# Mixture of experts, low-rank adapters and gated recurrence over 512 steps

A Trainium2 kernel in raw Bass, and a series of changes to it. Each change is traced through the code, then its result is given.

The kernel runs 32 blocks of 16 time steps, each block holding 128 tokens. In every step the tensor queue forms the reset, update and candidate gate products of a recurrence, the scalar queue applies Tanh, and the vector queue combines them with scans and splits the new state into a main part and a residue. Feed-forward, router, adapter and projection work for neighbouring blocks is slotted into the steps by `filling`, which runs seven steps behind the recurrence. The sync, scalar and Pool queues issue the DMAs, and the Pool queue computes router exponentials and clamps the scale sums from below. Counting semaphores order the queues, for example `r_done`, `z_done`, `st_hi`, `x_in` and `gates_in`.

## The inputs

The reference program's inputs, by name, type and shape:

~~~text
x: float32 [8, 512, 256]
cond_1024: float32 [8, 256]
L0_cond_router_w: float32 [8, 256]
L0_cond_router_t_w: float32 [8, 256]
L0_cond_router_bias: float32 [8]
L0_cond_sw1: float32 [512, 256]
L0_cond_sw3: float32 [512, 256]
L0_cond_sw2: float32 [256, 512]
L0_cond_rw1: float32 [8, 128, 256]
L0_cond_rw2: float32 [8, 256, 128]
L1_cond_W1: float32 [256, 256]
L1_cond_b1: float32 [256]
L1_cond_W2: float32 [256, 256]
L1_cond_b2: float32 [256]
L2_cond_base_up: float32 [256, 256]
L2_cond_base_down: float32 [256, 256]
L2_cond_ln_gamma: float32 [256]
L2_cond_ln_beta: float32 [256]
L2_cond_W1: float32 [256, 256]
L2_cond_bias1: float32 [256]
L2_cond_W2: float32 [256, 8192]
L2_cond_bias2: float32 [8192]
L3_cond_Wxz: float32 [256, 256]
L3_cond_bxz: float32 [256]
L3_cond_Whz: float32 [256, 256]
L3_cond_bhz: float32 [256]
L3_cond_Wxr: float32 [256, 256]
L3_cond_bxr: float32 [256]
L3_cond_Whr: float32 [256, 256]
L3_cond_bhr: float32 [256]
L3_cond_Wxh: float32 [256, 256]
L3_cond_bxh: float32 [256]
L3_cond_Whh: float32 [256, 256]
L3_cond_bhh: float32 [256]
L3_cond_Whq: float32 [256, 256]
L3_cond_bhq: float32 [256]
~~~

## The kernel

This version passes the check below. Parts that the changes do not touch are left out, as marked.

~~~python
from contextlib import ExitStack
import numpy as np
import concourse.bass as bass
from concourse import mybir
ALU = mybir.AluOpType
ACT = mybir.ActivationFunctionType
F32 = mybir.dt.float32
BF16 = mybir.dt.bfloat16
F16 = mybir.dt.float16
U32 = mybir.dt.uint32
AX_X = mybir.AxisListType.X
AX_XY = mybir.AxisListType.XY
P = 128
B, T, D = 8, 512, 256
KC = D // P
TOK = P
STEPS = TOK // B
BLOCKS = T // STEPS
HS = 512
EXPERTS, HR = 8, 128
RANK = 8
BR = B * RANK
ADAPT = 4 * RANK * D
HPARTS = 2
W_TOP, S_TOP = 14, 12
X_TOP, F_TOP = 14, 14
PARTS = ((0, 0), (0, 1), (1, 0))
SW1, SW3, RW1 = 0, HS, 2 * HS
X_RUN = 4 * KC * len(PARTS)
Y_RUN = KC * KC * len(PARTS)
TURN = 7
WARM = 7
WARM_CN, WARM_SHARED, WARM_GATED = 1, 4, 4
GATE_OPS = 13
QUADS = P // 32
EARLY = 12 * B
Z, R, H = range(3)
PAIRS = ((2, 1), (3, 0))
SPAN = 32
EPS_GATE, EPS_LN = 1e-9, 1e-5
LEAST_PEAK = 2.0 ** -40
EXPONENT_BITS = 0x7F800000
def count(m, per, extra=0):
    return m[0] * (2 * per) + ((m[1] + 1) * per + extra)
def pair_count(m, per):
    return m[0] * per + (m[1] // 2 + 1) * per
def step_count(m, s):
    return m[0] * (2 * STEPS) + (m[1] * STEPS + s + 1)
def fitted(m, per=1):
    return (m[1] - 1) * per
def token_start(m):
    return m[0] * (2 * TOK) + m[1] * TOK
def build(nc, a, out, gates_dram):
    with ExitStack() as ctx:
        def sb(name, shape, dt=F32):
            return ctx.enter_context(nc.sbuf_tensor(name, shape, dt))
        def ps(name, shape=(P, 512), dt=F32):
            return ctx.enter_context(nc.psum_tensor(name, list(shape), dt))
        def sem(name):
            return ctx.enter_context(nc.semaphore(name))
# ... lines 61 to 183 left out
        def flat(t):
            return t.rearrange("p k b a -> p (k b a)")
        def before(par, s):
            return (par, s - 1) if s else (1 - par, STEPS - 1)
# ... lines 188 to 249 left out
        def blocks(body):
            for b in range(BLOCKS):
                body((0, b), b % 2, b > 0, b < BLOCKS - 1, b < BLOCKS - 2, b < BLOCKS - 3)
        def filling(m, s):
            b, at = divmod(m[1] * STEPS + s - TURN, STEPS)
            return (0, b), b % 2, at, b > 0, 0 <= b < BLOCKS - 1, b < BLOCKS - 2, b < BLOCKS - 3
        def later(m, d):
            return (m[0], m[1] + d)
        @block.sync
        def _(sp):
            def load_x(m, par):
                at = token_start(m)
                sp.dma_start(xt[:, par], a["xT"][:, :, at:at + TOK]).then_inc(x_in[par], 16)
            def load_aw2(i):
                columns = slice(i * RANK * D, (i + 1) * RANK * D)
                sp.dma_start(aw2[:, :, columns], a["aw2"][:, :, columns]).then_inc(ad2_in[i], 16)
# ... lines 266 to 280 left out
            sp.dma_start(down[:], a["down"]).then_inc(l2_in, 16)
            load_aw2(3)
            load_aw2(0)
            sp.dma_start(up[:], a["up"]).then_inc(up_in, 16)
            sp.dma_start(wx[:, R], a["wx"][R]).then_inc(wxr_in, 16)
            sp.dma_start(wx[:, Z], a["wx"][Z]).then_inc(wxz_in, 16)
            sp.dma_start(wx[:, H], a["wx"][H]).then_inc(wxh_in, 16)
            sp.dma_start(wq[:], a["wq"]).then_inc(wq_in, 16)
            def store(m):
                at = token_start(m)
                sp.wait_ge(out_done, count(m, 1))
                sp.dma_start(out[:, :, at:at + TOK], osb[:]).then_inc(stored, 16)
            def spread_gates(r):
                sp.wait_ge(rows_ready, r)
                sp.wait_ge(gates_in, 16 * (r - 1))
                sp.dma_start(gates_dram, comb_rows[:]).then_inc(comb_out, 16)
                sp.wait_ge(comb_out, 16 * r)
                sp.wait_ge(ge47_done, r)
                sp.wait_ge(ge03_done, r)
                sp.dma_start(gates[:], gates_dram.rearrange("(q e) j -> q e j", q=QUADS)[:, 0:EXPERTS]
                             .partition_broadcast(P)).then_inc(gates_in, 16)
            def body(m, par, has_y, has_l23, has_l0, has_router):
                if m[1] == 0:
                    spread_gates(2)
                if has_router:
                    sp.wait_ge(x1_done, count(later(m, 1), KC))
                    load_x(later(m, 3), 1 - par)
                if has_y:
                    store(later(m, -1))
                if has_router:
                    spread_gates(m[1] + 3)
            blocks(body)
            at = token_start((0, BLOCKS - 1))
            sp.wait_ge(out_done, BLOCKS)
            sp.dma_start(out[:, :, at:at + EARLY], osb[:, :, 0:EARLY]).then_inc(stored, 16)
            sp.wait_ge(out_done, BLOCKS + 1)
# ... lines 317 to 319 left out
        def _(pool):
# ... lines 321 to 325 left out
            def exp_scores(m):
                pool.wait_ge(score_in, count(m, 1))
                pool.tensor_tensor(expn[:], euler[:], score[:], ALU.pow).then_inc(score_exp, 1)
            def fit_sum(m):
                pool.wait_ge(xsum_done, fitted(m))
                pool.tensor_scalar(xsum16[:], xsum[:], LEAST_PEAK, None, ALU.max).then_inc(xsum16_done, 1)
# ... lines 332 to 344 left out
            pool.wait_ge(w_scaled, 6)
            pool.tensor_tensor(whp[:, 1], wrest[:], whp[:, 0], ALU.subtract).then_inc(split_w, 1)
            fit_sum((0, 2))
            pool.wait_ge(scales_done, 2)
            fit_back((0, 2), 0)
            pool.wait_ge(qsum_done, 1)
            pool.tensor_scalar(qsum16[:], qsum[:], LEAST_PEAK, None, ALU.max).then_inc(qsum16_done, 1)
            def body(m, par, has_y, has_l23, has_l0, has_router):
                if has_router:
                    fit_sum(later(m, 3))
                    exp_scores(later(m, 3))
                    fit_back(later(m, 3), 1 - par)
            blocks(body)
        @block.tensor
        def _(pe):
            def mm(o, w, x, start, stop):
                return pe.matmul(o, w, x, start=start, stop=stop, skip_group_check=True)
            def mm_loaded(o, w, x, start, stop):
                return pe.add_instruction(mybir.InstMatmult(
# ... lines 364 to 366 left out
                    outs=[pe.lower_ap(o)]))
            def scores(m, par, slot=0):
                pe.wait_ge(x_in[par], pair_count(m, 16))
                for k in range(KC):
                    i = mm(score_ps[slot], xt[:, par, k], rw[:, k], k == 0, k == KC - 1)
                return i
            def up_chunks(ps_, w, par, chunks, done, last):
                for c in chunks:
                    for k in range(KC):
                        i = mm(ps_[:, c % 4 * TOK:(c % 4 + 1) * TOK], w[:, k, c * P:(c + 1) * P], xt[:, par, k],
                               k == 0, k == KC - 1)
                if last:
                    i.then_inc(done, 1)
            def x_products(m2, par, lo, hi):
                for n in range(lo, hi):
                    run, at = divmod(n, X_RUN)
                    c, at = divmod(at, KC * len(PARTS))
                    k, part = divmod(at, len(PARTS))
                    wpart, xpart = PARTS[part]
                    p_, base, done = ((A1, SW1, a1_done), (A3, SW3, a3_done), (E47, RW1 + HS, ex47_done),
                                      (A1, RW1, ex03_done))[run]
                    if n == 0:
                        if m2[1] == 2:
                            pe.wait_ge(upw_done, 4)
                        pe.wait_ge(xlo_done, fitted(m2))
                    if n == 3 * X_RUN:
                        pe.wait_ge(sa_done, count(m2, 1))
                    i = mm(p_[:, c * TOK:(c + 1) * TOK], upw[:, wpart, k, base + c * P:base + (c + 1) * P],
                           x16[:, par, xpart, k], at == 0, at == KC * len(PARTS) - 1)
                    if n % X_RUN == X_RUN - 1:
                        i.then_inc(done, 1)
                return i
            def sum_x(m, slot=0):
                pe.wait_ge(xsum16_done, fitted(m))
                mm(xsum_ps[slot], ones16[:], xsum16[:], True, True).then_inc(xtot_done, 1)
            def sum_q():
                pe.wait_ge(qsum16_done, 1)
                mm(qsum_ps, ones16[:], qsum16[:], True, True).then_inc(qtot_done, 1)
            def l0_out(half, kind, chunks, start=False, done=None):
                for n, c in enumerate(chunks):
                    w = sw2 if kind == "s" else rw2
                    g = gs[:, c * TOK:(c + 1) * TOK] if kind == "s" else ge[:, c // 4, c % 4 * TOK:(c % 4 + 1) * TOK]
                    i = mm(l0_ps[:, half], w[:, c, half * P:(half + 1) * P], g, start and n == 0, False)
                if done is not None:
                    i.then_inc(done, 1)
            def mid_base(m, halves_=range(KC)):
                for half in halves_:
                    for k in range(KC):
                        if half == 0:
                            pe.wait_ge(x2_done, count(m, KC, k + 1 - KC))
                        mm(mid_ps[:, half], down[:, k, half * P:(half + 1) * P], x2[:, k],
                           half == 0 and k == 0, False)
            def low_in_rank(x, start=False):
                for k in range(KC):
                    i = mm(low_ps, a2b1[:, k], x[:, k], start and k == 0, k == KC - 1)
                return i
            def mid_low(m):
                pe.wait_ge(um_done, count(m, 1))
                for half in range(KC):
                    i = mm(mid_ps[:, half], low[:, 1, half * P:(half + 1) * P], um[:], False, True)
                i.then_inc(mid_done, 1)
            def up_base(m, halves_=range(KC), start=False):
                for half in halves_:
                    for k in range(KC):
                        i = mm(mid_ps[:, half], up[:, k, half * P:(half + 1) * P], g2[:, k],
                           start and half == 0 and k == 0, False)
                return i
            def up_low(m):
                pe.wait_ge(vm_done, count(m, 1))
                for half in range(KC):
                    i = mm(mid_ps[:, half], low[:, 1, half * P:(half + 1) * P], vm[:], False, True)
                i.then_inc(l2_done, 1)
            def project_part(par, lo, hi):
                for n in range(lo, hi):
                    at, k = divmod(n, KC)
                    g, half = (R, Z, H)[at // KC], at % KC
                    o = z_ps[par][:, 0, half] if g == Z else rh_ps[par][:, g - 1, half]
                    i = mm(o, wx[:, g, k, half * P:(half + 1) * P], x3[:, par, k], False, False)
                return i
            def y_products(m, par, lo, hi):
                if m[1] == 0 and lo == 0:
                    pe.wait_ge(wq_low, KC)
# ... lines 449 to 454 left out
                if hi == Y_RUN:
                    i.then_inc(y_done, 1)
            def last_y(lo, hi):
                at = slice(lo * B, hi * B)
                for n, (wpart, spart) in enumerate(((0, 0), (1, 0), (0, 1))):
                    if spart == 1:
                        pe.wait_ge(st_low, STEPS * (BLOCKS - 1) + hi + 1)
                    for half in range(KC):
                        for k in range(KC):
                            i = mm(y_ps[:, half, at].rearrange("p (s b) -> p s b", b=B),
                                   wqp[:, wpart, k, half * P:(half + 1) * P], state[:, 1, lo:hi, k, :, 1 - spart],
                                   n == 0 and half == 0 and k == 0, n == 2 and k == KC - 1)
                i.then_inc(y_done, 1)
            def load_first(g, wpart):
                pe.ldweights(whp[:, wpart, g, 0, 0:P])
            def recur(p_, g, wpart, view, part, last=None, loaded=False):
                for half in range(KC):
                    for k in range(KC):
                        put = mm_loaded if loaded and half == 0 and k == 0 else mm
                        i = put(p_[:, half], whp[:, wpart, g, k, half * P:(half + 1) * P], view[:, k, part], False,
                               last is not None)
                if last is not None:
                    i.then_inc(last, 1)
            def update_gate(par, now, old):
                for wpart in range(HPARTS):
                    for half in range(KC):
                        for k in range(KC):
                            i = mm(z_ps[par][:, :, half, now].rearrange("p a c -> p c a"), whp[:, wpart, Z, k, half * P:(half + 1) * P],
                                   old[:, k], False, wpart == HPARTS - 1)
                return i
            def first_reset_gate():
                pr = rh_ps[0][:, 0, :, 0:B]
                parts = state[:, 1, STEPS - 1].rearrange("p k b a -> p k a b")
                pe.wait_ge(st_hi, 1)
                pe.wait_ge(st_low, 1)
                pe.wait_ge(split_w, 1)
                pe.wait_ge(seeded, 1)
                recur(pr, R, 0, parts, 1)
                recur(pr, R, 1, parts, 1)
                recur(pr, R, 0, parts, 0)
            def first_step():
                experts_03_chunk((0, 1), 1, 0)
                pe.wait_ge(x3_done, 1)
                pe.wait_ge(wx_scaled, 1)
                project_part(0, 0, 4).then_inc(r_done, 1)
                pe.wait_ge(wx_scaled, 2)
                pe.wait_ge(seeded, 2)
                project_part(0, 4, 8)
                update_gate(0, slice(0, B), state[:, 1, STEPS - 1]).then_inc(z_done, 1)
                pe.wait_ge(wx_scaled, 3)
                pe.wait_ge(rg_done, 1)
                project_part(0, 8, 12)
            def step(m, par, s):
                n = step_count(m, s)
                if n == 1:
                    first_step()
                    return
                now = slice(s * B, (s + 1) * B)
                pr = rh_ps[par][:, 0, :, now]
                bp, bs = before(par, s)
                old = state[:, bp, bs]
                parts = old.rearrange("p k b a -> p k a b")
                load_first(R, 0)
                pe.wait_ge(st_hi, n)
                recur(pr, R, 0, parts, 1, loaded=True)
                recur(pr, R, 1, parts, 1)
                load_first(R, 0)
                pe.wait_ge(st_low, n)
                recur(pr, R, 0, parts, 0, r_done, loaded=True)
                update_gate(par, now, old).then_inc(z_done, 1)
            def step_end(m, par, s):
                n = step_count(m, s)
                ph = rh_ps[par][:, 1, :, s * B:(s + 1) * B]
                load_first(H, 0)
                pe.wait_ge(rh_hi, n)
                recur(ph, H, 0, rhp, 0, loaded=True)
                recur(ph, H, 1, rhp, 0)
                load_first(H, 0)
                pe.wait_ge(rh_low, n)
                recur(ph, H, 0, rhp, 1, h_done, loaded=True)
            def set_bits(t):
                return mm(t[:, :], zeros[:, 0:P], zeros[:], True, True)
            def keep_busy(times):
                for n in range(times):
                    mm(A1[:, :], zeros[:, 0:P], zeros[:], True, True)
            def experts_03_chunk(m, par, c):
                if c == 0:
                    pe.wait_ge(sa_done, count(m, 1))
                    pe.wait_ge(xpow_done, 1)
                up_chunks(A1, rw1, par, range(c, c + 1), ex03_done, c == 3)
            def between_z_h(m, par, s, has_y, has_l23, has_l0, has_router):
                m1, m2 = later(m, 1), later(m, 2)
                q = 1 - par
                if has_y and s == 0:
                    y_products(later(m, -1), q, 0, 9)
                if has_l0:
                    if m[1] < 0 and s == 10:
                        experts_03_chunk(m2, par, 2)
                    if m[1] >= 0:
                        for at, lo, hi in ((1, 11, 20), (9, 52, 61), (10, 75, 84)):
                            if s == at:
                                x_products(m2, par, lo, hi)
                    if s == 11:
                        if has_router:
                            pe.wait_ge(xpow_done, fitted(later(m, 3)))
                        pe.wait_ge(gs_done, count(m2, 1))
                        l0_out(0, "s", (0, 1), start=True)
                    if s == 12:
                        l0_out(1, "s", (1, 2))
                    if s == 13:
                        l0_out(0, "r", (6, 7))
                    if s == 14:
                        l0_out(1, "r", (6, 7))
                        pe.wait_ge(ge03_done, count(m2, 1))
                    if s == 15:
                        l0_out(0, "r", (3,))
                        l0_out(1, "r", (0,))
                if has_l23:
                    if s == 2:
                        mid_base(m1, (1,))
                    if s == 3:
                        mid_low(m1)
                    if s == 4:
                        pe.wait_ge(g2_done, count(m1, 1))
                        low_in_rank(g2, start=True)
                    if s == 5:
                        pe.wait_ge(vm_done, count(m1, 1))
                        up_base(m1, (1,))
                    if s == 7:
                        project_part(q, 3, 5)
                    if s == 8:
                        project_part(q, 8, 10)
                if has_router and s == 6:
                    scores(later(m, 3), 1 - par).then_inc(scores_done, 1)
                if m[1] == BLOCKS - 2 and (s in (1, 6) or s > 8) or m[1] == BLOCKS - 1 and s > 0:
                    keep_busy(2)
            def between_steps(m, par, s, has_y, has_l23, has_l0, has_router):
                m1, m2 = later(m, 1), later(m, 2)
                q = 1 - par
                if has_y and s == 0:
                    y_products(later(m, -1), q, 9, Y_RUN)
                if has_l0:
                    if m[1] < 0 and s in (9, 10):
                        experts_03_chunk(m2, par, 2 * (s - 9) + 1)
                    if m[1] >= 0:
                        for at, lo, hi in ((0, 0, 11), (1, 20, 24), (2, 24, 28), (3, 28, 42), (4, 42, 46), (5, 46, 48),
                                           (8, 48, 52), (9, 61, 75), (10, 84, 96)):
                            if s == at:
                                x_products(m2, par, lo, hi)
                    if s == 11:
                        l0_out(0, "s", (2, 3))
                        l0_out(1, "s", (0,))
                    if s == 12:
                        l0_out(1, "s", (3,))
                        pe.wait_ge(ge47_done, count(m2, 1))
                        l0_out(0, "r", (4, 5))
                    if s == 13:
                        l0_out(1, "r", (4, 5))
                    if s == 14:
                        l0_out(0, "r", (0, 1, 2))
                    if s == 15:
                        l0_out(1, "r", (1, 2, 3), done=l0_done)
                        if m[1] < 0:
                            sum_q()
                if has_l23:
                    if s == 1:
                        mid_base(m1, (0,))
                    if s == 2:
                        low_in_rank(x2).then_inc(u_done, 1)
                    if s == 4:
                        up_base(m1, (0,)).then_inc(v_done, 1)
                    if s == 5:
                        up_low(m1)
                    if s == 6:
                        pe.wait_ge(x3_done, count(m1, 1))
                        pe.wait_ge(seeded, 2 * (m1[1] + 1))
                        project_part(q, 0, 3)
                    if s == 7:
                        if has_router:
                            sum_x(later(m, 3))
                        project_part(q, 5, 8)
                    if s == 8:
                        project_part(q, 10, 12)
                if m[1] == BLOCKS - 2 and (s > 8 or s in (3,)) or m[1] == BLOCKS - 1 and s > 0 and s != 5:
                    keep_busy(3)
                if m[1] == BLOCKS - 1 and s == 5:
                    pe.wait_ge(ysb_done, BLOCKS - 1)
                    last_y(0, EARLY // B)
                if m[1] == BLOCKS - 2 and s in (0, 5, 8):
                    keep_busy(1)
            def body(m, par, has_y, has_l23, has_l0, has_router):
                for s in range(STEPS):
                    step(m, par, s)
                    between_z_h(*filling(m, s))
                    step_end(m, par, s)
                    between_steps(*filling(m, s))
            def shared_up(m, par):
                pe.wait_ge(l0w_in, 16)
                up_chunks(A1, sw1, par, range(4), a1_done, True)
            def gated_up(m, par):
                pe.wait_ge(l0w3_in, 16)
                up_chunks(A3, sw3, par, range(4), a3_done, True)
            def experts_47(m, par):
                pe.wait_ge(l0r_in, 16)
                up_chunks(E47, rw1, par, range(4, 8), ex47_done, True)
            def experts_03(m, par):
                pe.wait_ge(sa_done, count(m, 1))
                up_chunks(A1, rw1, par, range(0, 4), ex03_done, True)
# ... lines 663 to 674 left out
            def out_47(m):
                pe.wait_ge(ge47_done, count(m, 1))
                l0_out(0, "r", (4, 5, 6, 7))
                l0_out(1, "r", (4, 5, 6, 7))
            def out_03(m):
                pe.wait_ge(ge03_done, count(m, 1))
                l0_out(0, "r", (0, 1, 2, 3))
                l0_out(1, "r", (0, 1, 2, 3), done=l0_done)
# ... lines 683 to 694 left out
            def warm(times):
                for n in range(times):
                    mm(gate_rh[0][:, :], zeros[:, 0:P], zeros[:], True, True)
# ... lines 698 to 703 left out
            i.then_inc(setup_pe, 1)
            scores(m0, 0).then_inc(scores_done, 1)
            warm(WARM_CN)
            pe.wait_ge(ident_in, 16)
# ... lines 708 to 715 left out
            gated_up(m0, 0)
            scores(m1, 1, 1).then_inc(scores_done, 1)
            pe.wait_ge(l1_in, 16)
            for half in range(KC):
# ... lines 720 to 743 left out
            for k in range(KC):
                i = mm(score_ps[0], xahead[:, k], rw[:, k], k == 0, k == KC - 1)
            i.then_inc(scores_done, 1)
            out_03(m0)
            set_bits(gate_rh[1])
# ... lines 749 to 766 left out
            pe.wait_ge(score_in, 3)
            up_chunks(E47, rw1, 1, range(4, 5), ex47_done, False)
            pe.wait_ge(ready_dve, 4)
            low_in_rank(x2).then_inc(u_done, 1)
            set_bits(gate_rh[0]).then_inc(bits_set, 1)
            up_chunks(E47, rw1, 1, range(5, 6), ex47_done, False)
            pe.wait_ge(sa_done, 2)
            sum_x((0, 2), 1)
            adapt(1, 0)
            up_chunks(E47, rw1, 1, range(6, 8), ex47_done, True)
            pe.wait_ge(low_dve, 2)
            mid_low(m0)
            pe.wait_ge(g2_done, 1)
            pe.wait_ge(gs_done, 2)
            for k in range(KC):
                i = mm(A3[:, 0:TOK], a2b1[:, k], g2[:, k], k == 0, k == KC - 1)
            i.then_inc(v_done, 1)
            adapt(1, 1)
            pe.wait_ge(up_in, 16)
            up_base(m0, start=True)
            pe.wait_ge(vm_done, 1)
            pe.wait_ge(low_dve, 3)
            up_low(m0)
            set_bits(gate_z[0]).then_inc(bits_set, 1)
            first_reset_gate()
            pe.wait_ge(x_in[0], 32)
            blocks(body)
            pe.wait_ge(ysb_done, BLOCKS)
            pe.wait_ge(st_hi, STEPS * BLOCKS + 1)
            last_y(EARLY // B, STEPS)
        @block.scalar
        def _(act):
            def func(o, i, f, **kw):
                return act.activation(o, i, f, **kw)
            def tanh_a1(m, scale=0.5):
                act.wait_ge(a1_done, count(m, 1))
                func(sig1[:], A1[:, :], ACT.Tanh, scale=scale).then_inc(a1_sig, 1)
            def gelu_experts(m, group, p_, ready, done, scale=1.0):
                act.wait_ge(ready, count(m, 1))
                func(pe_e[:, group], p_[:, :], ACT.Gelu, scale=scale).then_inc(done, 1)
            def sum_sizes(m, x):
                func(spent[:], x, ACT.Abs, accum_out=xsum[:]).then_inc(xsum_done, 1)
            def split_x(m, par):
                act.wait_ge(xfit_done, fitted(m))
                func(x16[:, par, 0], xt[:, par], ACT.Copy, scale=xfit[:]).then_inc(xhi_done, 1)
            def out_rows(m, hi=TOK):
                act.wait_ge(y_done, count(m, 1))
                for half in range(KC):
                    i = func(ysb[:, half, 0:hi], y_ps[:, half, 0:hi], ACT.Identity, scale=yscale[:],
                             bias=bq[:, half:half + 1])
                i.then_inc(ysb_done, 1)
            def last_x3():
                act.wait_ge(x3_done, BLOCKS)
                for half in range(KC):
                    i = func(x3b[:, half], x3[:, 1, half, EARLY:TOK], ACT.Identity, bias=bq[:, half:half + 1])
                i.then_inc(x3b_done, 1)
            def gelu_mid(m):
                act.wait_ge(mid_done, count(m, 1))
                func(g2[:], mid_ps, ACT.Gelu).then_inc(g2_done, 1)
            def after(m, par, s, has_y, has_l23, has_l0, has_router):
                m1, m2 = later(m, 1), later(m, 2)
                q = 1 - par
# ... lines 829 to 849 left out
                if has_l0 and m[1] >= 0:
                    if s == 2:
                        act.wait_ge(undo_done, fitted(m2, 3))
                        tanh_a1(m2, undo[:, 1 - q, 0:1])
                    if s == 10:
# ... lines 855 to 859 left out
                if has_router and s == 5:
                    act.wait_ge(x_in[q], pair_count(later(m, 3), 16))
                    sum_sizes(later(m, 3), xt[:, q])
                if has_router and s == 9:
                    split_x(later(m, 3), q)
            def split_q(k):
                if k == 0:
                    act.wait_ge(qfit_done, 2)
                func(wqp[:, 0, k], wq[:, k], ACT.Copy, scale=qfit[:]).then_inc(wq_hi, 1)
            def seed_rh(par):
                func(gate_rh[par][:, :].rearrange("p (a t) -> p a t", a=4), seed[:, 0:2].rearrange("p g k -> p (g k)").unsqueeze(2).to_broadcast([P, 4, TOK]),
                     ACT.Copy).then_inc(seeded, 1)
            def seed_z(par):
                func(gate_z[par][:, :].rearrange("p (a t) -> p a t", a=4), seed[:, 2:4].rearrange("p g k -> p (g k)").unsqueeze(2).to_broadcast([P, 4, TOK]),
                     ACT.Copy).then_inc(seeded, 1)
            tanh_scale = [act.alloc_register(f"tanh_scale{g}") for g in range(3)]
            def body(m, par, has_y, has_l23, has_l0, has_router):
                for s in range(STEPS):
                    n = step_count(m, s)
                    now = slice(s * B, (s + 1) * B)
                    act.wait_ge(r_done, n)
                    func(rg[:], rh_ps[par][:, 0, :, now], ACT.Tanh, scale=tanh_scale[R]).then_inc(rg_done, 1)
                    bp, bs = before(par, s)
                    act.wait_ge(st_all, n)
                    func(halves[:, bp, :, bs * B:(bs + 1) * B], hist[:, bp, bs, :, :, 1], ACT.Copy, scale=0.5).then_inc(half_done, 1)
                    act.wait_ge(zsum_done, n)
                    func(zg[:], zsum[:], ACT.Tanh, scale=tanh_scale[Z]).then_inc(zg_done, 1)
                    act.wait_ge(h_done, n)
                    func(hin[:, :, :, 0], rh_ps[par][:, 1, :, now], ACT.Tanh, scale=tanh_scale[H]).then_inc(ht_done, 1)
                    after(*filling(m, s))
            act.dma_start(rtw[:], a["rtw"]).then_inc(l0_in, 16)
            act.dma_start(rw[:], a["rw"]).then_inc(l0_in, 16)
            act.dma_start(rbias[:], a["rbias"].partition_broadcast(P)).then_inc(const_in, 16)
            act.dma_start(iota[:], a["iota"]).then_inc(const_in, 16)
            act.dma_start(xt[:, 1], a["xT"][:, :, TOK:2 * TOK]).then_inc(x_in[1], 16)
            act.dma_start(lnab[:], a["lnab"]).then_inc(lnab_in, 16)
            act.dma_start(bx[:], a["bx"]).then_inc(bias_in, 16)
            act.dma_start(bh[:], a["bh"]).then_inc(bias_in, 16)
            act.dma_start(bq[:], a["bq"]).then_inc(bq_in, 16)
            act.dma_start(own[:], a["own"]).then_inc(own_in, 16)
            act.dma_start(xahead[:], a["xT"][:, :, 2 * TOK:3 * TOK]).then_inc(ahead_in, 16)
            act.dma_start(abias[:], a["abias"]).then_inc(abias_in, 16)
            m0, m1 = (0, 0), (0, 1)
# ... lines 903 to 906 left out
            gelu_experts(m0, 0, A1, ex03_done, pe03_done)
            act.wait_ge(rows_ready, 1)
            act.dma_start(gates_dram, comb_rows[:]).then_inc(comb_out, 16)
            act.wait_ge(setup_dve, 8)
            func(l1sig[:], l1pre[:], ACT.Tanh, scale=0.5).then_inc(setup_act, 1)
            act.wait_ge(lnab_in, 16)
            act.wait_ge(setup_pe, 5)
            act.wait_ge(zeroed, 1)
            for half in range(KC):
                i = func(ah[:, half, SPAN - B:SPAN], gate_z[0][:, half * B:(half + 1) * B], ACT.Gelu,
                         bias=lnab[:, 2, half:half + 1])
            i.then_inc(setup_act, 1)
            act.wait_ge(x1_done, KC)
            act.dma_start(xt[:, 0], a["xT"][:, :, 2 * TOK:3 * TOK]).then_inc(x_in[0], 16)
            tanh_a1(m1)
            act.wait_ge(scales_done, 1)
            for g in range(3):
                func(wrest[:, g], wh[:, g], ACT.Copy, scale=wscale[:, g:g + 1]).then_inc(w_scaled, 1)
            act.wait_ge(comb_out, 16)
            act.dma_start(gates[:], gates_dram.rearrange("(q e) j -> q e j", q=QUADS)[:, 0:EXPERTS]
                          .partition_broadcast(P)).then_inc(gates_in, 16)
            for g in range(3):
                func(whp[:, 0, g], wh[:, g], ACT.Copy, scale=wscale[:, g:g + 1]).then_inc(w_scaled, 1)
            act.wait_ge(scales_done, 2)
            func(upw[:, 0, :, SW1:SW1 + HS], sw1[:], ACT.Copy, scale=fscale[:]).then_inc(upw_hi, 1)
            func(upw[:, 0, :, SW3:SW3 + HS], sw3[:], ACT.Copy, scale=fscale[:]).then_inc(upw_hi, 1)
            act.wait_ge(ahead_in, 16)
            sum_sizes((0, 2), xahead[:])
            for k in range(KC):
                func(upw[:, 0, k, RW1:], rw1[:, k], ACT.Copy, scale=fscale[:]).then_inc(upw_hi, 1)
            for g in (Z, R, H):
                act.reg_load(tanh_scale[g], unscale[0:1, g:g + 1].bitcast(U32))
            gelu_mid(m0)
# ... lines 940 to 954 left out
        def _(dve):
            def add_router_bias(m, slot=0):
                dve.wait_ge(scores_done, count(m, 1))
                dve.scalar_tensor_tensor(score[:], score_ps[slot], -1.0, tbias[:], ALU.mult, ALU.subtract)\
                   .then_inc(score_in, 1)
# ... lines 960 to 997 left out
            def comb_to_rows(m):
                dve.wait_ge(gating, count(m, GATE_OPS))
                if m[1] > 1:
                    dve.wait_ge(comb_out, 16 * (m[1] - 1))
                dve.transpose(comb_rows[:], comb[:]).then_inc(rows_ready, 1)
            def fit_q():
                dve.wait_ge(qtot_done, 1)
# ... lines 1005 to 1009 left out
            def rest_q(k):
                dve.wait_ge(wq_hi, k + 1)
                dve.scalar_tensor_tensor(wqp[:, 1, k], wq[:, k], qfit[:], wqp[:, 0, k], ALU.mult, ALU.subtract)\
                   .then_inc(wq_low, 1)
# ... lines 1014 to 1020 left out
            def silu_a1(m):
                dve.wait_ge(a1_sig, count(m, 1))
                dve.scalar_tensor_tensor(sa[:], sig1[:], 1.0, A1[:, :], ALU.add, ALU.mult).then_inc(sa_done, 1)
            def times_a3(m):
                dve.wait_ge(a3_done, count(m, 1))
                dve.wait_ge(sa_done, count(m, 1))
                dve.tensor_tensor(gs[:], sa[:], A3[:, :], ALU.mult).then_inc(gs_done, 1)
# ... lines 1028 to 1037 left out
            def times_spread(m, group, mine, done):
                dve.wait_ge(mine, count(m, 1))
                dve.wait_ge(spread_done, 2 * m[1] + 2 - group)
                dve.tensor_tensor(ge[:, group], pe_e[:, group], spread_ps[group][:, :], ALU.mult).then_inc(done, 1)
            def times_gate_part(m, group, part, mine, done):
                columns = slice(part * 2 * TOK, (part + 1) * 2 * TOK)
                at = 4 * group + 2 * part
                if part == 0:
                    dve.wait_ge(mine, count(m, 1))
                    dve.wait_ge(gates_in, 16 * m[1])
                i = dve.tensor_tensor(ge[:, group, columns].rearrange("p (e q j) -> p e q j", e=2, q=QUADS),
                                      pe_e[:, group, columns].rearrange("p (e q j) -> p e q j", e=2, q=QUADS),
# ... lines 1050 to 1052 left out
            def fit_x(m, slot=0):
                dve.wait_ge(xtot_done, fitted(m))
                dve.tensor_scalar(xpow[:].bitcast(U32), xsum_ps[slot].bitcast(U32), EXPONENT_BITS, None,
                                  ALU.bitwise_and).then_inc(xpow_done, 1)
            def fit_x_end(m):
                dve.wait_ge(xpow_done, fitted(m))
                dve.reciprocal(xfit[:], xpow[:]).then_inc(xfit_done, 1)
# ... lines 1060 to 1065 left out
            def rest_up(n, at, w):
                dve.wait_ge(upw_hi, n)
                dve.scalar_tensor_tensor(upw[:, 1, :, at:at + HS], w, fscale[:], upw[:, 0, :, at:at + HS],
                                         ALU.mult, ALU.subtract).then_inc(upw_done, 1)
            def finish_l0(m, par):
                dve.wait_ge(l0_done, count(m, 1))
                for k in range(KC):
                    dve.scalar_tensor_tensor(x1[:, k], l0_ps[:, k], 1.0 / 6.0, xt[:, par, k], ALU.mult, ALU.add)\
                       .then_inc(x1_done, 1)
            def l1(m, k):
                dve.wait_ge(x1_done, count(m, KC, k + 1 - KC))
                g = gate2[:, k].unsqueeze(1).to_broadcast([P, STEPS, B])
                dve.tensor_tensor(x2[:, k].rearrange("p (t b) -> p t b", b=B),
                                  x1[:, k].rearrange("p (t b) -> p t b", b=B), g, ALU.mult).then_inc(x2_done, 1)
            def keep_own(m, dst, part, ready, done):
                dve.wait_ge(ready, count(m, 1))
                dve.tensor_tensor(dst[:], own[:, part], low_ps, ALU.mult).then_inc(done, 1)
            def finish_l2(m, par):
                dve.wait_ge(l2_done, count(m, 1))
                dve.scalar_tensor_tensor(x3[:, par], x2[:], 2.0, mid_ps, ALU.mult, ALU.add).then_inc(x3_done, 1)
            def y_add(m, par, hi=TOK):
                dve.wait_ge(ysb_done, count(m, 1))
                if m[1] > 0:
                    dve.wait_ge(stored, count(m, 16, -16))
                dve.tensor_tensor(osb[:, :, 0:hi], ysb[:, :, 0:hi], x3[:, par, :, 0:hi], ALU.add).then_inc(out_done, 1)
            def early(m, par, s, has_y, has_l23, has_l0, has_router):
                m1, m2, m3 = later(m, 1), later(m, 2), later(m, 3)
                q = 1 - par
# ... lines 1094 to 1120 left out
                if has_router:
# ... lines 1122 to 1131 left out
                    if s == 10:
                        rest_x(m3, q, 0)
            def late(m, par, s, has_y, has_l23, has_l0, has_router):
                m1, m3 = later(m, 1), later(m, 3)
                if has_l23:
# ... lines 1137 to 1144 left out
                if m[1] == 0 and s == 0:
                    fit_q()
            def body(m, par, has_y, has_l23, has_l0, has_router):
                for s in range(STEPS):
                    n = step_count(m, s)
                    bp, bs = before(par, s)
                    old = hist[:, bp, bs, :, :, 1]
                    new = hist[:, par, s]
                    early(*filling(m, s))
                    dve.wait_ge(rg_done, n)
                    dve.scalar_tensor_tensor(rhp[:, :, 0], rg[:], 1.0, old, ALU.add, ALU.mult).then_inc(rh_hi, 1)
                    dve.scalar_tensor_tensor(rh[:], rg[:], 1.0, old, ALU.add, ALU.mult).then_inc(rh_all, 1)
                    z_now = z_ps[par][:, :, :, s * B:(s + 1) * B]
                    dve.wait_ge(z_done, n)
                    dve.tensor_reduce(zsum[:], z_now.rearrange("p a k c -> p k c a"), AX_X, ALU.add).then_inc(zsum_done, 1)
                    dve.wait_ge(rh_all, n)
                    dve.tensor_tensor(rhp[:, :, 1], rh[:], rhp[:, :, 0], ALU.subtract).then_inc(rh_low, 1)
                    late(*filling(m, s))
                    dve.wait_ge(zg_done, n)
                    dve.scalar_tensor_tensor(zin[:, :, :, 1], zg[:], -1.0, nsscale[:], ALU.add, ALU.mult)
                    dve.wait_ge(half_done, n)
                    dve.scalar_tensor_tensor(hin[:, :, :, 1], zg[:], 1.0, halves[:, bp, :, bs * B:(bs + 1) * B], ALU.add, ALU.mult).then_inc(zh_done, 1)
                    dve.wait_ge(ht_done, n)
                    dve.wait_ge(zh_done, n)
                    dve.tensor_tensor_scan(flat(state[:, par, s]), flat(zin[:]), flat(hin[:]), 0.0, ALU.mult, ALU.add)\
                       .then_inc(st_hi, 1)
                    dve.tensor_tensor_scan(flat(new), flat(zin[:]), flat(hin[:]), 0.0, ALU.mult, ALU.add).then_inc(st_all, 1)
                    dve.wait_ge(st_all, n + 1)
                    dve.tensor_tensor(state[:, par, s, :, :, 0], new[:, :, :, 1], state[:, par, s, :, :, 1], ALU.subtract)\
                       .then_inc(st_low, 1)
            c_ = [0]
            def link(i):
                c_[0] += 1
                i.then_inc(setup_dve, 1)
                dve.wait_ge(setup_dve, c_[0])
# ... lines 1180 to 1197 left out
            def gates_whole(m):
                for k in range(GATE_OPS):
                    gate_op(m, k)
# ... lines 1201 to 1291 left out
            def add_low_bias(p, ready):
                dve.wait_ge(adapt_pe, ready)
                dve.tensor_tensor(low[:, p], pair_ps[p], abias[:, p], ALU.add).then_inc(low_dve, 1)
# ... lines 1295 to 1317 left out
def kernel(**inputs):
# ... lines 1319 to 1321 left out
    def rows(w):
        return np.ascontiguousarray(w.reshape(-1, P, w.shape[-1]).transpose(1, 0, 2))
    def vec(v):
        return v.reshape(KC, P).T
# ... lines 1326 to 1330 left out
    arrays = {
# ... lines 1332 to 1352 left out
        "iota": np.tile(np.arange(EXPERTS, dtype=np.float32), (P, 1)),
# ... lines 1354 to 1358 left out
    for name, v in arrays.items():
        v = np.ascontiguousarray(v)
        feeds[f"in_{name}"] = v
        handles[name] = nc.dram_tensor(f"in_{name}", v.shape, mybir.dt.from_np(v.dtype), kind="ExternalInput").ap()
    out = nc.dram_tensor("out_0", (P, KC, T * B), F32, kind="ExternalOutput").ap()
    gates_dram = nc.dram_tensor("gates_t", (P, 32), F32).ap()
# ... lines 1365 to 1369 left out
~~~

## The check

Each version is built for the chip and then run in the instruction-level simulator with its race detector on. The run must end, and the outputs must be finite and agree with the reference within bounds. A version can fail by a data race (a PSUM bank conflict among them), a semaphore race, a deadlock, NaN or inf, wrong values, a read of memory that it has not written, or a refusal by the build. The simulator fills memory that was never written with NaN and refuses most reads of bytes that still belong to an earlier tile.

## Change 1, to the kernel above

This one passes the check and is taken as given; some later changes start from it.

~~~diff
--- before.py
+++ after.py
@@ -290,17 +290,22 @@
                 at = token_start(m)
                 sp.wait_ge(out_done, count(m, 1))
                 sp.dma_start(out[:, :, at:at + TOK], osb[:]).then_inc(stored, 16)
+            sp.wait_ge(x1_done, KC)
+            load_x((0, 2), 0)
             def spread_gates(r):
-                sp.wait_ge(rows_ready, r)
-                sp.wait_ge(gates_in, 16 * (r - 1))
-                sp.dma_start(gates_dram, comb_rows[:]).then_inc(comb_out, 16)
+                if r > 1:
+                    sp.wait_ge(rows_ready, r)
+                    sp.wait_ge(gates_in, 16 * (r - 1))
+                    sp.dma_start(gates_dram, comb_rows[:]).then_inc(comb_out, 16)
                 sp.wait_ge(comb_out, 16 * r)
-                sp.wait_ge(ge47_done, r)
-                sp.wait_ge(ge03_done, r)
+                if r > 1:
+                    sp.wait_ge(ge47_done, r)
+                    sp.wait_ge(ge03_done, r)
                 sp.dma_start(gates[:], gates_dram.rearrange("(q e) j -> q e j", q=QUADS)[:, 0:EXPERTS]
                              .partition_broadcast(P)).then_inc(gates_in, 16)
             def body(m, par, has_y, has_l23, has_l0, has_router):
                 if m[1] == 0:
+                    spread_gates(1)
                     spread_gates(2)
                 if has_router:
                     sp.wait_ge(x1_done, count(later(m, 1), KC))
@@ -493,7 +498,6 @@
                 recur(pr, R, 1, parts, 1)
                 recur(pr, R, 0, parts, 0)
             def first_step():
-                experts_03_chunk((0, 1), 1, 0)
                 pe.wait_ge(x3_done, 1)
                 pe.wait_ge(wx_scaled, 1)
                 project_part(0, 0, 4).then_inc(r_done, 1)
@@ -776,6 +780,7 @@
             up_chunks(E47, rw1, 1, range(6, 8), ex47_done, True)
             pe.wait_ge(low_dve, 2)
             mid_low(m0)
+            experts_03_chunk(m1, 1, 0)
             pe.wait_ge(g2_done, 1)
             pe.wait_ge(gs_done, 2)
             for k in range(KC):
@@ -807,6 +812,7 @@
             def sum_sizes(m, x):
                 func(spent[:], x, ACT.Abs, accum_out=xsum[:]).then_inc(xsum_done, 1)
             def split_x(m, par):
+                act.wait_ge(x_in[par], pair_count(m, 16))
                 act.wait_ge(xfit_done, fitted(m))
                 func(x16[:, par, 0], xt[:, par], ACT.Copy, scale=xfit[:]).then_inc(xhi_done, 1)
             def out_rows(m, hi=TOK):
@@ -916,15 +922,10 @@
                 i = func(ah[:, half, SPAN - B:SPAN], gate_z[0][:, half * B:(half + 1) * B], ACT.Gelu,
                          bias=lnab[:, 2, half:half + 1])
             i.then_inc(setup_act, 1)
-            act.wait_ge(x1_done, KC)
-            act.dma_start(xt[:, 0], a["xT"][:, :, 2 * TOK:3 * TOK]).then_inc(x_in[0], 16)
             tanh_a1(m1)
             act.wait_ge(scales_done, 1)
             for g in range(3):
                 func(wrest[:, g], wh[:, g], ACT.Copy, scale=wscale[:, g:g + 1]).then_inc(w_scaled, 1)
-            act.wait_ge(comb_out, 16)
-            act.dma_start(gates[:], gates_dram.rearrange("(q e) j -> q e j", q=QUADS)[:, 0:EXPERTS]
-                          .partition_broadcast(P)).then_inc(gates_in, 16)
             for g in range(3):
                 func(whp[:, 0, g], wh[:, g], ACT.Copy, scale=wscale[:, g:g + 1]).then_inc(w_scaled, 1)
             act.wait_ge(scales_done, 2)
~~~

## Change 2, on top of change 1

This one passes the check and is taken as given; some later changes start from it.

~~~diff
--- before.py
+++ after.py
@@ -480,9 +480,12 @@
                                last is not None)
                 if last is not None:
                     i.then_inc(last, 1)
-            def update_gate(par, now, old):
+            def update_gate_first(par, now, old):
+                for k in range(KC):
+                    mm(z_ps[par][:, 0, 0, now], whp[:, 1, Z, k, 0:P], old[:, k, :, 1], False, False)
+            def update_gate(par, now, old, low_halves=range(KC)):
                 for wpart in range(HPARTS):
-                    for half in range(KC):
+                    for half in range(KC) if wpart == 0 else low_halves:
                         for k in range(KC):
                             i = mm(z_ps[par][:, :, half, now].rearrange("p a c -> p c a"), whp[:, wpart, Z, k, half * P:(half + 1) * P],
                                    old[:, k], False, wpart == HPARTS - 1)
@@ -522,6 +525,7 @@
                 pe.wait_ge(st_hi, n)
                 recur(pr, R, 0, parts, 1, loaded=True)
                 recur(pr, R, 1, parts, 1)
+                update_gate_first(par, now, old)
                 load_first(R, 0)
                 pe.wait_ge(st_low, n)
                 recur(pr, R, 0, parts, 0, r_done, loaded=True)
@@ -555,7 +559,7 @@
                     if m[1] < 0 and s == 10:
                         experts_03_chunk(m2, par, 2)
                     if m[1] >= 0:
-                        for at, lo, hi in ((1, 11, 20), (9, 52, 61), (10, 75, 84)):
+                        for at, lo, hi in ((1, 10, 20), (9, 50, 60), (10, 73, 83)):
                             if s == at:
                                 x_products(m2, par, lo, hi)
                     if s == 11:
@@ -585,11 +589,11 @@
                         pe.wait_ge(vm_done, count(m1, 1))
                         up_base(m1, (1,))
                     if s == 7:
-                        project_part(q, 3, 5)
+                        project_part(q, 2, 4)
                     if s == 8:
-                        project_part(q, 8, 10)
+                        project_part(q, 7, 9)
                 if has_router and s == 6:
-                    scores(later(m, 3), 1 - par).then_inc(scores_done, 1)
+                    scores(later(m, 3), 1 - par)
                 if m[1] == BLOCKS - 2 and (s in (1, 6) or s > 8) or m[1] == BLOCKS - 1 and s > 0:
                     keep_busy(2)
             def between_steps(m, par, s, has_y, has_l23, has_l0, has_router):
@@ -601,10 +605,14 @@
                     if m[1] < 0 and s in (9, 10):
                         experts_03_chunk(m2, par, 2 * (s - 9) + 1)
                     if m[1] >= 0:
-                        for at, lo, hi in ((0, 0, 11), (1, 20, 24), (2, 24, 28), (3, 28, 42), (4, 42, 46), (5, 46, 48),
-                                           (8, 48, 52), (9, 61, 75), (10, 84, 96)):
+                        for at, lo, hi in ((0, 0, 10), (1, 20, 24), (2, 24, 28), (3, 28, 41), (4, 41, 45), (5, 45, 48),
+                                           (9, 60, 73), (10, 83, 96)):
                             if s == at:
                                 x_products(m2, par, lo, hi)
+                    if s == 6:
+                        i = x_products(m2, par, 48, 50)
+                        if has_router:
+                            i.then_inc(scores_done, 1)
                     if s == 11:
                         l0_out(0, "s", (2, 3))
                         l0_out(1, "s", (0,))
@@ -632,13 +640,13 @@
                     if s == 6:
                         pe.wait_ge(x3_done, count(m1, 1))
                         pe.wait_ge(seeded, 2 * (m1[1] + 1))
-                        project_part(q, 0, 3)
-                    if s == 7:
+                        project_part(q, 0, 2)
                         if has_router:
                             sum_x(later(m, 3))
-                        project_part(q, 5, 8)
+                    if s == 7:
+                        project_part(q, 4, 7)
                     if s == 8:
-                        project_part(q, 10, 12)
+                        project_part(q, 9, 12)
                 if m[1] == BLOCKS - 2 and (s > 8 or s in (3,)) or m[1] == BLOCKS - 1 and s > 0 and s != 5:
                     keep_busy(3)
                 if m[1] == BLOCKS - 1 and s == 5:
@@ -794,7 +802,6 @@
             up_low(m0)
             set_bits(gate_z[0]).then_inc(bits_set, 1)
             first_reset_gate()
-            pe.wait_ge(x_in[0], 32)
             blocks(body)
             pe.wait_ge(ysb_done, BLOCKS)
             pe.wait_ge(st_hi, STEPS * BLOCKS + 1)
~~~

## Change 3, on top of change 2

~~~diff
--- before.py
+++ after.py
@@ -529,7 +529,7 @@
                 load_first(R, 0)
                 pe.wait_ge(st_low, n)
                 recur(pr, R, 0, parts, 0, r_done, loaded=True)
-                update_gate(par, now, old).then_inc(z_done, 1)
+                update_gate(par, now, old, (1,)).then_inc(z_done, 1)
             def step_end(m, par, s):
                 n = step_count(m, s)
                 ph = rh_ps[par][:, 1, :, s * B:(s + 1) * B]
~~~

The change makes `update_gate` in `step` run its `whp[:, 1]` matmuls for half 1 only. Two things are to be checked: whether half 0 of `z_ps` still receives, through `update_gate_first`, every `whp[:, 1]` product that the bounds require, and whether `tensor_reduce` into `zsum` may read half 0 of `z_ps` after `z_done` when no matmul there carries `stop=True`.

`update_gate_first` multiplies `whp[:, 1, Z, k, 0:P]` by `old[:, k, :, 1]`, the main part of the state, for both `k`, and adds into plane 0 of half 0. `update_gate` still runs `whp[:, 0]` on both state parts for both halves. `tensor_reduce` adds the two planes, so it does not matter which plane holds a product. Half 0 thus receives main by main, main by residue and residue by main, each once. Only residue by residue is absent, and `recur` leaves that product out for the R and H gates too. The first step calls `update_gate` with all halves.

`z_done` is raised by the last matmul, on half 1. The Trainium skill's TensorE page says matmuls complete in program order, so half 0 is written by then. Its PSUM page says `last_mm` behaves like no flag, so on the chip a missing `stop=True` leaves the sum readable, and `mm` passes `skip_group_check=True`.

The vector queue waits for `z_done` at `n` before the reduce. The next `update_gate_first` waits for a `st_hi` that the same queue raises after that reduce, so the bank is not shared.

Verdict: it passes the check.

Result: the version passed the check.

## Change 4, on top of change 1

~~~diff
--- before.py
+++ after.py
@@ -780,7 +780,6 @@
             up_chunks(E47, rw1, 1, range(6, 8), ex47_done, True)
             pe.wait_ge(low_dve, 2)
             mid_low(m0)
-            experts_03_chunk(m1, 1, 0)
             pe.wait_ge(g2_done, 1)
             pe.wait_ge(gs_done, 2)
             for k in range(KC):
@@ -794,7 +793,6 @@
             up_low(m0)
             set_bits(gate_z[0]).then_inc(bits_set, 1)
             first_reset_gate()
-            pe.wait_ge(x_in[0], 32)
             blocks(body)
             pe.wait_ge(ysb_done, BLOCKS)
             pe.wait_ge(st_hi, STEPS * BLOCKS + 1)
~~~

The change removes the call `experts_03_chunk(m1, 1, 0)` from the tensor queue's setup, and its wait for `x_in[0]` to reach 32 before `blocks(body)`. Two things are to be checked: whether the first `TOK` columns of `A1` hold block 1's `rw1` product when `ex03_done` is raised, and whether the remaining chunks write `A1` only after its readers behind `sa_done` and `xpow_done` have finished.

Chunk 0 of block 1's `rw1` product belongs in `A1[:, 0:TOK]`. In the version it starts from, `first_step` no longer issues it, and the setup call was its one issue. The remaining calls for block 1 come at filling positions 9 and 10 of block -1: `2 * (s - 9) + 1` gives chunks 1 and 3, and `between_z_h` gives chunk 2. Chunk 3 raises `ex03_done`, and `gelu_experts` then reads all 512 columns of `A1`.

Columns 0 to 127 still hold what setup left there. By the skill's PSUM page a starting matmul clears written-bits and not data, so the stale numbers are read as finite values. `HR` is 128, so this is all of expert 0's hidden layer. `l0_out(0, "r", (0, 1, 2))` and `l0_out(1, "r", (0,))` multiply it by `rw2[:, 0]`, and block 1's first layer is wrong.

As for the readers of `A1`, `pe.wait_ge(sa_done, 2)` still stands in setup, and chunk 1 follows the `rh_hi` wait in `step_end`, which the vector queue raises inside its loop. `split_x` keeps its own `x_in` wait. The missing chunk decides.

Verdict: it gives wrong values.

Result: the version gave wrong values.

~~~text
output 0 (8, 512, 256): relative error 2.402e-02 (under 2e-2 is asked for); farthest at (5, 18, 26): -9136.142578125 for -14329.1279296875
~~~

## Change 5, on top of change 1

~~~diff
--- before.py
+++ after.py
@@ -794,7 +794,6 @@
             up_low(m0)
             set_bits(gate_z[0]).then_inc(bits_set, 1)
             first_reset_gate()
-            pe.wait_ge(x_in[0], 32)
             blocks(body)
             pe.wait_ge(ysb_done, BLOCKS)
             pe.wait_ge(st_hi, STEPS * BLOCKS + 1)
@@ -812,7 +811,6 @@
             def sum_sizes(m, x):
                 func(spent[:], x, ACT.Abs, accum_out=xsum[:]).then_inc(xsum_done, 1)
             def split_x(m, par):
-                act.wait_ge(x_in[par], pair_count(m, 16))
                 act.wait_ge(xfit_done, fitted(m))
                 func(x16[:, par, 0], xt[:, par], ACT.Copy, scale=xfit[:]).then_inc(xhi_done, 1)
             def out_rows(m, hi=TOK):
~~~

The change removes two waits on `x_in`: the tensor queue's before `blocks(body)`, and the scalar queue's at the head of `split_x`. Two things are to be checked: whether `split_x` for block 2 is ordered after the sync queue's `load_x((0, 2), 0)` has landed in `xt[:, 0]`, and whether `split_x` for later blocks is covered by the `x_in` wait before `sum_sizes`.

`load_x((0, 2), 0)` on the sync queue takes `x_in[0]` from 16 to 32. In the first step, `filling((0, 0), 0)` yields block -1 at position 9, where `after` calls `split_x((0, 2), 0)`. What is left in `split_x` is `xfit_done` at `fitted((0, 2))` = 1, a scale computed from `xahead`. The step's `r_done` wait used to sit behind the tensor queue's `x_in[0]` wait at 32; with that line gone it sits behind none. The load waits for `x1_done` on another queue, and its issue says nothing about its landing. Both ties to the count of 32 are cut, so the read of `xt[:, 0]` and the DMA's write are unordered.

For block 3 onwards, `after` runs `act.wait_ge(x_in[q], pair_count(later(m, 3), 16))` at position 5, and `split_x` follows at position 9 on the same queue, so these blocks are covered.

Block -1 enters `filling` at position 9 and never passes position 5. Its `sum_sizes((0, 2), xahead[:])` in setup waits for `ahead_in`, which is no cover for `xt`. Block 2 is a data race.

Verdict: it fails with a data race.

Result: the version failed with a data race.

~~~text
RaceCondition: Single-core race (core 0)
READ(xt) without proper synchronization with prior op WRITE(xt) that updates x_in0 to 32, but this READ only waited on x_in0 >= 16. The prior op is SDMA packets on HWDGE queue of SP (qSPDynamicHW) engines 0,1,2,3,4,5,6,7,8,9,10,11,12,13,14,15 (#24 on engine 0).
Prior Instruction I-77 :  SP DMACopy wait:S[x1_done]>=2 out=[dt.float32@xt_set:[[512, 128], [128, 2], [1, 128]]] in=[dt.float32@in_xT_set+256:[[4096, 256], [1, 1], [1, 128]]] queue=qSPDynamicHW mode=Copy oob_is_err=True cce_op=AluOpType.bypass single_packet=False ant_dge_precooked=False  update:S[x_in0]+=16
[cut]
~~~

## Change 6, on top of change 2

~~~diff
--- before.py
+++ after.py
@@ -529,7 +529,7 @@
                 load_first(R, 0)
                 pe.wait_ge(st_low, n)
                 recur(pr, R, 0, parts, 0, r_done, loaded=True)
-                update_gate(par, now, old).then_inc(z_done, 1)
+                update_gate(par, now, old, (1,)).then_inc(z_done, 1)
             def step_end(m, par, s):
                 n = step_count(m, s)
                 ph = rh_ps[par][:, 1, :, s * B:(s + 1) * B]
@@ -802,6 +802,7 @@
             up_low(m0)
             set_bits(gate_z[0]).then_inc(bits_set, 1)
             first_reset_gate()
+            pe.wait_ge(x_in[0], 32)
             blocks(body)
             pe.wait_ge(ysb_done, BLOCKS)
             pe.wait_ge(st_hi, STEPS * BLOCKS + 1)
@@ -819,7 +820,6 @@
             def sum_sizes(m, x):
                 func(spent[:], x, ACT.Abs, accum_out=xsum[:]).then_inc(xsum_done, 1)
             def split_x(m, par):
-                act.wait_ge(x_in[par], pair_count(m, 16))
                 act.wait_ge(xfit_done, fitted(m))
                 func(x16[:, par, 0], xt[:, par], ACT.Copy, scale=xfit[:]).then_inc(xhi_done, 1)
             def out_rows(m, hi=TOK):
~~~

The change limits the `whp[:, 1]` matmuls of `update_gate` in `step` to half 1, and moves the wait for block 2's `x_in[0]` from `split_x` back to the tensor queue. Two things are to be checked: whether `update_gate_first` supplies the `whp[:, 1]` products half 0 of `z_ps` needs, and whether the tensor queue's wait orders `split_x` after the load into `xt[:, 0]` through `r_done`.

`update_gate_first` adds `whp[:, 1]` times `old[:, k, :, 1]`, the main state part, into plane 0 of half 0, for both `k`. `update_gate` adds `whp[:, 0]` times both state parts to both halves, and `tensor_reduce` sums the planes. Half 0 holds three products once each and lacks only residue by residue, as `recur` does for the other gates. `z_done` sits on the last matmul, and matmuls complete in program order, so half 0 is complete when the vector queue reads it.

`pe.wait_ge(x_in[0], 32)` stands before `blocks(body)`. The first 16 is block 0's load and the second is `load_x((0, 2), 0)`. `first_step` raises `r_done` to 1 after that wait, and the scalar queue waits for `r_done` at 1 before `after` reaches `split_x((0, 2), 0)` at filling position 9 in the same step. The split therefore follows the landing. Blocks from 3 on have the `x_in` wait before `sum_sizes` at position 5, earlier on the same queue.

The wait can be met: the load needs `x1_done` at 2, which follows `out_03(m0)`, issued earlier on the tensor queue.

Verdict: it passes the check.

Result: the version passed the check.

## Change 7, on top of change 1

~~~diff
--- before.py
+++ after.py
@@ -794,7 +794,6 @@
             up_low(m0)
             set_bits(gate_z[0]).then_inc(bits_set, 1)
             first_reset_gate()
-            pe.wait_ge(x_in[0], 32)
             blocks(body)
             pe.wait_ge(ysb_done, BLOCKS)
             pe.wait_ge(st_hi, STEPS * BLOCKS + 1)
@@ -926,6 +925,9 @@
             act.wait_ge(scales_done, 1)
             for g in range(3):
                 func(wrest[:, g], wh[:, g], ACT.Copy, scale=wscale[:, g:g + 1]).then_inc(w_scaled, 1)
+            act.wait_ge(comb_out, 16)
+            act.dma_start(gates[:], gates_dram.rearrange("(q e) j -> q e j", q=QUADS)[:, 0:EXPERTS]
+                          .partition_broadcast(P)).then_inc(gates_in, 16)
             for g in range(3):
                 func(whp[:, 0, g], wh[:, g], ACT.Copy, scale=wscale[:, g:g + 1]).then_inc(w_scaled, 1)
             act.wait_ge(scales_done, 2)
~~~

The change removes the tensor queue's wait on `x_in[0]` before `blocks(body)` and adds a scalar-queue load of `gates` that increments `gates_in`, while `spread_gates(1)` stays on the sync queue. Two things are to be checked: whether all writes and reads of `gates` are ordered, with each `gates_in` count standing for the intended load, and whether every reader of block 2 in `xt[:, 0]` follows its load.

The scalar queue writes `gates_dram` once, which brings `comb_out` to 16. `spread_gates(1)` on the sync queue waits for `comb_out` at 16 and then loads `gates[:]`. The added scalar lines wait for the same 16 and load the same `gates[:]`. Neither waits for any `gates_in` count, so two DMAs on different queues write one buffer with nothing between them. The skill's DMA page leaves only a completion semaphore to order them.

The counts are spoiled too. Both loads add 16, so `gates_in` reaches 32 with block 1's gates alone. `times_gate_part` for block 2 waits for 16 * 2, which no longer proves that round 2 has loaded. Round 2's own wait for 16 can also pass while one of the two loads is still reading `gates_dram`. The two unordered writes of `gates` come before either of these.

For `xt[:, 0]`, `split_x` itself waits for `x_in[0]` at `pair_count((0, 2), 16)` = 32. `finish_l0` for block 2 runs in a later step, behind `rg_done` counts that the scalar queue raises after that wait. Those two readers hold; the writes of `gates` are a data race.

Verdict: it fails with a data race.

Result: the version failed with a data race.

~~~text
RaceCondition: Single-core race (core 0)
WRITE(gates) without proper synchronization with prior op WRITE(gates) that updates gates_in to 16, but this WRITE only waited on gates_in >= 0. Both are SDMA packets (numbered per (queue, engine) ring, over the whole run, in the order their producers registered them): prior is packets on HWDGE queue of SP (qSPDynamicHW) engines 0,1,2,3,4,5,6,7,8,9,10,11,12,13,14,15 (#25 on engine 0); current is packets on HWDGE queue of Activation (qActDynamicHW) engines 0,1,2,3,4,5,6,7,8,9,10,11,12,13,14,15 (#13 on engine 0): different DMA queues, and nothing but a waited semaphore orders packets across queu [cut]
[cut]
~~~
